# A change to a kernel

A Trainium2 kernel in raw Bass. Each change is traced through the code before it is run; then its result is given, and at the end why.

## The inputs

From the reference program:

~~~python
kernel_name = 'mk_decoder_preln_d1_seqx_r8_92eac3'
~~~

The reference program's inputs, by name, type and shape:

~~~text
x: float32 [16, 256, 128]
ctx_1024: float32 [16, 64, 128]
mask_BxSxS2_ik1: int32 [16, 256, 64]
L0_attn_W_q: float32 [128, 128]
L0_attn_W_k: float32 [128, 128]
L0_attn_W_v: float32 [128, 128]
L0_attn_W_out: float32 [128, 128]
L0_xattn_Wq: float32 [1024, 128]
L0_xattn_bq: float32 [1024]
L0_xattn_Wk: float32 [1024, 128]
L0_xattn_bk: float32 [1024]
L0_xattn_Wv: float32 [1024, 128]
L0_xattn_bv: float32 [1024]
L0_xattn_Wo: float32 [128, 1024]
L0_xattn_bo: float32 [128]
L0_ffn_w_router: float32 [8, 128]
L0_ffn_w1: float32 [8, 512, 128]
L0_ffn_b1: float32 [8, 512]
L0_ffn_w2: float32 [8, 128, 512]
L0_ffn_b2: float32 [8, 128]
~~~

## The kernel

This version passes the check below. Parts that the changes do not touch are left out, as marked.

~~~python
from contextlib import ExitStack
import concourse.bass as bass
import concourse.mybir as mybir
import numpy as np
F32, F32R, BF16 = mybir.dt.float32, mybir.dt.float32r, mybir.dt.bfloat16
I32, U32 = mybir.dt.int32, mybir.dt.uint32
ALU, ACT, AX = mybir.AluOpType, mybir.ActivationFunctionType, mybir.AxisListType
P = 128
NB, S, D = 16, 256, 128
ST = S // P
NH, DK = 16, 8
T2, DX = 64, 64
NX = 16
NPAIR = NX // 2
NE, FF = 8, 512
# ... lines 16 to 22 left out
MASKED = -1e20
SCALE_A, SCALE_B = DK ** -0.5, DX ** -0.5
# ... lines 25 to 27 left out
GROUPS = (10, 6)
FIRST = tuple(sum(GROUPS[:g]) for g in range(len(GROUPS)))
# ... lines 30 to 32 left out
NT = tuple((n * 2 * S - NE) // TN + NE for n in GROUPS)
TILE0 = tuple(sum(NT[:g]) for g in range(len(GROUPS) + 1))
TILES = [(g, i) for g in range(len(GROUPS)) for i in range(NT[g])]
TMAX = max(NT)
BESIDE = {11: 3, 12: 4, 13: 4, 14: 5, 15: 5}
NW = 4
WARM = {"turn_x2": {j: 8 for j in range(5, 11)}, "rank": {j: 8 for j in range(0, 5)}, "turn_p": {j: 8 for j in range(0, 11)}}
LATE = sum(BESIDE.values())
NL = 2 * NW
AHEAD = NL - 2
NX_IN = 5
COMBINED = {}
COMBINED_LATE = {30: 0, 31: 1, 32: 2, 33: 3, 34: 4, 35: 5, 36: 6, 38: 7, 40: 8, 42: 9}
SPLIT = {j: (j,) for j in range(NE)}
UNITS = {j: (2 * j + 6, 2 * j + 7) for j in range(-1, 5)}
EVENTS = (
    "const_p const_v const_k_ones const_ones const_ident_b query_side const_query fold_ps fold_hi fold_lo spread vec_ps vec_rows turn_vec_ps "
    "wqk_split ctx_split b2_parts vecs bv_cols ubias_ps ubias key_ps key_kept val_ps val_dve "
    "tri estride "
    "rstd_a xn turn_x xt xt_hi xt_lo qk_ps part0 rest part1 part2 "
    "v_ps v_cols max_ps max_a turn_max neg2 max_kept key_sc probs pv "
# ... lines 54 to 60 stand in the diff
LOADS = (
    "wqk xk_xq xb ctx xv_xo wv_wo bo_wr_b2 w1 w1_out b2_out a_out_0 a_out_1 u_out_0 u_out_1 x parts_out stacks_0 stacks_1 max_rows a_in "
    "mask_in u_in scatter zero tile_0 tile_1 tile_2 tile_3 late_0 late_1 late_2 late_3 y_out_0 y_out_1 gather_0 gather_1 out "
).split()
class Waits:
    def __init__(self, eng, sem):
        self.eng, self.sem, self.passed = eng, sem, {}
    def wait_ge(self, event, count):
        if count > self.passed.get(event, 0):
            self.passed[event] = count
            self.eng.wait_ge(self.sem[event], count)
class Ring:
    def __init__(self, space, freed):
        self.space, self.freed, self.user, self.place = space, freed, {}, {}
        self.order = list(range(len(space)))
    def take(self, pe, kind, *at):
        n = self.order.pop(0)
# ... lines 78 to 92 left out
    def at(self, kind, *at):
        return self.place[(kind, *at)]
def f32(ap):
    return ap.bitcast(F32)
def build(nc, x, ctx_t, mask, attn_w, xq, xk, xv, xo, xbias, bo, w_router, w1, w2, b2, out):
    with ExitStack() as stack:
        program(nc, stack, x, ctx_t, mask, attn_w, xq, xk, xv, xo, xbias, bo, w_router, w1, w2, b2, out)
def program(nc, stack, x, ctx_t, mask, attn_w, xq, xk, xv, xo, xbias, bo, w_router, w1, w2, b2, out):
    def sb(name, shape, dt=F32):
        return stack.enter_context(nc.sbuf_tensor(name, shape, dt))
# ... lines 103 to 106 left out
    a_all = dram("a_all", [NB, P, NX * T2], F32)
    u_all = dram("u_all", [NB, P, NPAIR * D], F32)
# ... lines 109 to 129 left out
    q_stack, k_stack = ([sb(f"{c}_stack_{n}", [P, NH // 2, S], BF16) for n in range(2)] for c in "qk")
    max_a = sb("max_a", [P, ST, NH])
    max_parts, max_rest = sb("max_parts", [P, ST, NPIECE, NH], BF16), sb("max_rest", [P, ST, NH])
    max_rows = sb("max_rows", [NPIECE * NH, S], BF16)
    probs = [sb(f"probs{n}", [P, 4, S]) for n in range(NPROB)]
    o_cols, rec_a, attn = sb("o_cols", [P, 4, S]), sb("rec_a", [P, ST, NH]), sb("attn", [P, ST, NH, DK])
    attn_t = sb("attn_t", [P, S])
    x2, xn2 = sb("x2", [P, ST, D]), sb("xn2", [P, ST, D])
    x2_bo = [sb(f"x2_bo_{n}", [P, ST, D]) for n in range(2)]
    x2t_hi, x2t_lo = sb("x2t_hi", [P, S], F32R), sb("x2t_lo", [P, S], F32R)
    stats_b, moments_b = sb("stats_b", [P, 2, ST, 6]), sb("moments_b", [P, 2, ST, 2])
    rstd_b = sb("rstd_b", [P, 2, ST])
    buffer0, buffer1 = sb("buffer0", [P, 4, 1024]), sb("buffer1", [P, 4, 1024])
    a_b, u_b = buffer0[:, 0, :], buffer0[:, 1, :].rearrange("p (q d) -> p q d", d=D)
    s_b = buffer1[:, 0:2, :].rearrange("p m (h t) -> p m h t", h=NX)
    p_t = buffer1[:, 2:4, :].rearrange("p a n -> p (a n)").rearrange("p (q s) -> p q s", q=NPAIR)
    a_hi, a_lo = sb("a_hi", [P, NX * T2], F32R), sb("a_lo", [P, NX * T2], F32R)
# ... lines 147 to 154 stand in the diff
    pos, base, sel = sb("pos", [P, ST, NE]), sb("base", [P, NE]), sb("sel", [P, ST, 2, NE])
    slot_f, slots = sb("slot_f", [P, NB, ST * 2]), sb("slots", [P, NB, ST * 2], U32)
    estride = sb("estride", [P, len(GROUPS), NE])
    tri, iota_t, iota_ti = sb("tri", [P, NE, NE]), sb("iota_t", [P, TMAX]), sb("iota_ti", [P, TMAX], I32)
    count, tiles_i = sb("count", [P, NE], I32), sb("tiles_i", [P, NE], I32)
    tiles, before_p, before = sb("tiles", [P, NE]), sb("before_p", [P, NE, NE]), sb("before", [P, NE])
    ge, skipped_p = sb("ge", [P, TMAX, NE]), sb("skipped_p", [P, TMAX, NE])
    expert_f, skipped, x_at_f = sb("expert_f", [P, TMAX]), sb("skipped", [P, TMAX]), sb("x_at_f", [P, TMAX])
    table = [sb(f"table_{g}", [1, 2, NT[g]], I32) for g in range(len(GROUPS))]
    zero_at = [sb(f"zero_at_{g}", [1, NE], I32) for g in range(len(GROUPS))]
    moved, y_slot_f = sb("moved", [P, NE]), sb("y_slot_f", [P, max(GROUPS) * ST * 2])
    moved_p, y_slots = sb("moved_p", [P, max(GROUPS) * ST * 2, NE]), sb("y_slots", [P, NB, ST * 2], U32)
    nothing = sb("nothing", [P, TN // P, D])
    b2p = [sb(f"b2p_{n}", [NPIECE, D], BF16) for n in range(NW)]
    setup_or_hidden, ctx_r = sb("setup_or_hidden", [P, 4 * 1024 + 16]), sb("ctx_r", [P, 2 * NB * T2], F32R)
    taken = 0
    def part_of(shared, size):
        nonlocal taken
        taken += size
        return shared[:, taken - size:taken]
    w1_t = [part_of(fold_gh, 2 * FF) for n in range(NW)]
# ... lines 176 to 184 left out
    ctx = part_of(setup_or_hidden, NB * T2)
    taken = 0
    ctx_hi, ctx_lo = part_of(ctx_r, NB * T2), part_of(ctx_r, NB * T2)
    x3_all = fold_w[:, :].rearrange("p (b m d) -> p b m d", b=NB, m=ST)
# ... lines 189 to 209 left out
    sem = {n: nc.alloc_semaphore(n) for n in EVENTS}
    sem.update({n: nc.alloc_semaphore(f"dma_{n}") for n in LOADS})
    def inside(b):
        return 0 <= b < NB
    def first_of(b):
        return b in FIRST
    def last_of(b):
        return b + 1 in FIRST or b + 1 == NB
# ... lines 218 to 229 left out
    def tile_at(j, k):
        before_it = sum(BESIDE.get(i, 0) for i in range(j))
        return before_it + k if k < BESIDE.get(j, 0) else None
    big = Ring([big0, big1, sums], {
# ... lines 234 to 237 left out
        "max": lambda b, u: [("max_a", 8 * b + u + 1)],
        "key": lambda b, u: [("probs", 8 * b + u + 1)],
        "xs": lambda b, m: [("masked", 2 * b + m + 1)],
        "up": lambda t: [("gelu", t + 1)],
        "sums": lambda b: [("o_cols", b + 1)],
    })
    small = Ring([small0, small1], {
        "vec": lambda: [("vec_rows", 1)],
        "turn_vec": lambda: [("vecs", 1)],
        "turn_x": lambda b: [("xt_lo", b + 1)],
        "qk": lambda b: [("rest", b + 1)],
        "v": lambda b: [("v_cols", b + 1)],
        "turn_max": lambda b: [("max_kept", b + 1)],
        "turn_o": lambda b, m: [("attn", 2 * b + m + 1)],
        "turn_attn": lambda b: [("attn_t", b + 1)],
        "proj": lambda b: [("x2", b + 1)],
        "turn_x2": lambda b: [("x2t_lo", b + 1)],
# ... lines 255 to 262 stand in the diff
    def tensor_program(eng):
        pe = Waits(eng, sem)
        def three_passes(out, w_hi, w_lo, x_hi, x_lo, start=True):
            eng.matmul(out, w_hi, x_hi, start=start, stop=False)
            eng.matmul(out, w_hi, x_lo, start=False, stop=False)
            return eng.matmul(out, w_lo, x_hi, start=False, stop=True)
        def for_scores(b, m):
            return big.at("xs", b, m) if ("xs", b, m) in big.place else big.take(pe, "xs", b, m)
        def warm(b, step):
            if not inside(b) or b - 1 not in WARM[step]:
                return
            ps = for_scores(b, 0)
            for _ in range(WARM[step][b - 1]):
                eng.matmul(ps[:, 0:2 * P], wqk_hi[:, 0, :], wqk_hi[:, :, :].rearrange("p c n -> p (c n)"),
                           start=True, stop=True)
        def fold(k, left, right):
            pe.wait_ge("xk_xq" if k < 2 else "xv_xo", 32)
# ... lines 280 to 347 left out
        def values(b):
            if not inside(b):
                return
            pe.wait_ge("wv_wo", 16)
            pe.wait_ge("xt", b + 1)
            ps = small.take(pe, "v", b)
            for m in range(ST):
                last = eng.matmul(ps[:, m * P:(m + 1) * P], xt[b % 2][:, m * P:(m + 1) * P], wv_wo[:, 0, :],
                                  start=True, stop=True)
            last.then_inc(sem["v_ps"], 1)
# ... lines 358 to 500 left out
        def route(b):
# ... lines 502 to 505 left out
            ps = small.take(pe, "route", b)
# ... lines 507 to 509 left out
            last.then_inc(sem["route"], 1)
        def rank(b):
# ... lines 512 to 515 left out
            pe.wait_ge("chosen", b + 1)
            ps = small.take(pe, "rank", b)
            steps = [(0, earlier, 0), (1, ones_b, 0), (1, earlier, 1), (2, ones_b, 0), (2, ones_b, 1)]
            for n, (to, w, m) in enumerate(steps):
                for k in range(2):
                    last = eng.matmul(ps[:, to * NE:(to + 1) * NE], w[:, :], one_hot[:, b, m, k, :],
                                      start=(k == 0 and (n == 0 or steps[n - 1][0] != to)),
                                      stop=(k == 1 and (n + 1 == len(steps) or steps[n + 1][0] != to)))
            last.then_inc(sem["rank"], 1)
        def down(t):
            if t is None:
                return
            pe.wait_ge("gelu", t + 1)
            ps = small.take(pe, "down", t)
            for m in range(TN // P):
                eng.matmul(ps[:, m * D:(m + 1) * D], ones_b[0:NPIECE, :], b2_of(t), start=True, stop=False)
                for f in range(FB):
# ... lines 533 to 539 stand in the diff
            max_scores(a - 1 + 1, 5)
            times_v(a - 1, 7)
            max_scores(a - 1 + 1, 6)
            if j == -4:
                fold(0, fxk, fxq)
                fold(1, fxk, fxq)
            values(a - 1 + 1)
            turn_o(bb)
            turn_s(t[0])
            max_scores(a - 1 + 1, 7)
            if j == -2:
                for n in range(4):
                    key_side(n)
                    value_side(n)
            turn_x3(d - 1)
            turn_s(t[1])
            turn_attn(bb)
# ... lines 557 to 560 left out
            project(bb)
# ... lines 562 to 565 left out
            route(c)
# ... lines 567 to 576 left out
            warm(bb, "turn_x2")
            turn_x2(bb)
            down(t[1])
            warm(bb, "rank")
            rank(c)
            warm(bb, "turn_p")
# ... lines 583 to 585 left out
            cross_scores(bb, 0)
# ... lines 587 to 589 left out
            cross_scores(bb + 1 - 1, 1)
# ... lines 591 to 620 left out
        first = sum(BESIDE.values())
        turn_s(first)
        for t in range(first, len(TILES)):
            if t + 1 < len(TILES):
# ... lines 625 to 628 left out
        down(len(TILES) - 1)
    def scalar_program(eng):
# ... lines 631 to 747 left out
        def exp_b(b, m):
# ... lines 749 to 751 left out
            eng.activation(s_b[:, m, :, :], s_b[:, m, :, :], ACT.Exp, scale=SCALE_B).then_inc(sem["exp_b"], 1)
        def keep_x3t(b):
            if not inside(b):
                return
            ac.wait_ge("route", b)
# ... lines 757 to 770 left out
            ac.wait_ge("up", t + 1)
            ps = big.at("up", t)
            for f in range(FB):
                last = eng.activation(hidden[t % 2][:, f, :], ps[:, f * TN:(f + 1) * TN], ACT.Gelu,
                                      bias=w2_of(t)[:, FB * D + f:FB * D + f + 1])
            last.then_inc(sem["gelu"], 1)
        def keep_y(t):
            if t is None:
                return
            g, i = TILES[t]
            ac.wait_ge(f"y_out_{t % 2}", 16 * (t // 2))
            ac.wait_ge("down", t + 1)
            eng.activation(y[t % 2][:, :, :].rearrange("p m d -> p (m d)"), small.at("down", t)[:, 0:TN // P * D],
                           ACT.Copy).then_inc(sem["y"], 1)
            ac.wait_ge("y", t + 1)
            eng.dma_start(y_dram[g][i * TN:(i + 1) * TN, :].rearrange("(n p) d -> p n d", p=P),
                          y[t % 2][:, :, :]).then_inc(sem[f"y_out_{t % 2}"], 16)
# ... lines 788 to 794 stand in the diff
            keep_x3t(d - 1 + 1 - 1)
            if j == -2:
                for n in range(4):
                    key_keep(n)
            keep_s(t[1])
            keep_attn_t(bb)
            keep_a(bb - 1 + 1)
            for n in UNITS.get(j, ())[0:1]:
                key_keep(n)
            keep_max(a)
            keep_s(t[2])
            gelu(t[0])
            keep_s(t[3])
            gelu(t[1])
            keep_xt(l)
            apply_x2(bb)
            keep_y(t[0])
            keep_x2t(bb)
# ... lines 813 to 838 left out
            keep_o(bb + 1)
# ... lines 840 to 842 left out
            for b in COMBINED.get(j - 1, ()) if j < NB else ():
                store_out(b)
        first = sum(BESIDE.values())
        stored = [b for j in COMBINED if j + 1 >= NB for b in COMBINED[j]]
        keep_s(first)
        for t in range(first, len(TILES)):
            if t + 1 < len(TILES):
# ... lines 850 to 855 left out
            if t - 2 in COMBINED_LATE:
                store_out(COMBINED_LATE[t - 2])
        keep_y(len(TILES) - 1)
        for t in range(len(TILES) - 2, len(TILES)):
            if t in COMBINED_LATE:
                store_out(COMBINED_LATE[t])
    def vector_program(eng):
        ve = Waits(eng, sem)
        def constants():
# ... lines 865 to 882 left out
            eng.tensor_tensor(tri[:, :, :], iota8[:, :].unsqueeze(2).to_broadcast([P, NE, NE]),
                              iota8[:, :].unsqueeze(1).to_broadcast([P, NE, NE]), ALU.is_ge).then_inc(sem["tri"], 1)
            for g in range(len(GROUPS)):
                eng.tensor_scalar(estride[:, g, :], iota8[:, :], float(STRIDE[g]), None, ALU.mult).then_inc(
# ... lines 887 to 908 left out
        def query_side():
            ve.wait_ge("xk_xq", 32)
            eng.tensor_tensor(fxq[:, :, 0:D - 1], fxq[:, :, 0:D - 1],
                              fxq[:, :, D - 1:D].to_broadcast([P, NPAIR, D - 1]), ALU.subtract).then_inc(
# ... lines 913 to 916 left out
        def spread_biases():
# ... lines 918 to 923 left out
            eng.tensor_copy(bv_cols[:, :, :], xb[:, 2, :].unsqueeze(2).to_broadcast([P, NPAIR, P])).then_inc(
# ... lines 925 to 979 left out
                return
            m, h0 = u // 4, 4 * (u % 4)
            ve.wait_ge("neg2", b)
            ve.wait_ge("max_ps", 8 * b + u + 1)
            eng.tensor_reduce(max_a[:, m, h0:h0 + 4].rearrange("p (a half) -> p half a", half=2), big.at("max", b, u)[:, :].rearrange(
                "p (half a t) -> p half a t", half=2, a=2), AX.X, ALU.max).then_inc(sem["max_a"], 1)
        def split_max(b):
            if not inside(b):
                return
            ve.wait_ge("turn_max", b)
            ve.wait_ge("max_a", 8 * (b + 1))
            eng.tensor_scalar(max_parts[:, :, 0, :], max_a[:, :, :], -1.0, None, ALU.mult).then_inc(sem["neg_step"], 1)
            ve.wait_ge("neg_step", 3 * b + 1)
            eng.scalar_tensor_tensor(max_rest[:, :, :], max_a[:, :, :], -1.0, max_parts[:, :, 0, :], ALU.mult,
                                     ALU.subtract).then_inc(sem["neg_step"], 1)
            ve.wait_ge("neg_step", 3 * b + 2)
            eng.tensor_copy(max_parts[:, :, 1, :], max_rest[:, :, :]).then_inc(sem["neg_step"], 1)
# ... lines 997 to 1010 stand in the diff
            if not inside(b):
                return
            for m in range(ST):
                ve.wait_ge("turn_o", 2 * b + m + 1)
                cols = small.at("turn_o", b, m)[:, :].rearrange("p (h w) -> p h w", w=32)
                eng.reciprocal(rec_a[:, m, :], cols[:, :, DK]).then_inc(sem["rec_a"], 1)
                ve.wait_ge("rec_a", 2 * b + m + 1)
                eng.tensor_tensor(attn[:, m, :, :], cols[:, :, 0:DK],
                                  rec_a[:, m, :].unsqueeze(2).to_broadcast([P, NH, DK]), ALU.mult).then_inc(
                    sem["attn"], 1)
        def norm_b(src, k, b):
            ve.wait_ge("x2" if k == 0 else "x3", b + 1)
            for m in range(ST):
                last = eng.bn_stats(stats_b[:, k, m, :], src[:, m, :])
            last.then_inc(sem[f"moments_{k + 2}"], 1)
            ve.wait_ge(f"moments_{k + 2}", 2 * b + 1)
            for m in range(ST):
# ... lines 1028 to 1045 left out
        def masked(b, m):
# ... lines 1047 to 1049 left out
            ve.wait_ge("mask", b + 1)
# ... lines 1051 to 1053 left out
            eng.tensor_tensor(s_b[:, m, :, :], big.at("xs", b, m)[:, :].rearrange("p (h t) -> p h t", h=NX),
                              mask_neg[:, m, :].unsqueeze(1).to_broadcast([P, NX, T2]), ALU.add).then_inc(
                sem["masked"], 1)
            ve.wait_ge("masked", 2 * b + m + 1)
# ... lines 1058 to 1064 left out
        def invert_sums(b):
# ... lines 1066 to 1068 left out
            ve.wait_ge("any_step", b + 1)
            eng.reciprocal(rec_b[:, :, :], rec_b[:, :, :]).then_inc(sem["rec_step"], 1)
            ve.wait_ge("rec_step", 2 * b + 1)
            eng.scalar_tensor_tensor(rec_b[:, :, :], any_b[:, :].unsqueeze(2).to_broadcast([P, ST, NX]), 0.0,
                                     rec_b[:, :, :], ALU.is_equal, ALU.mult).then_inc(sem["rec_step"], 1)
# ... lines 1074 to 1077 left out
            ve.wait_ge("xo_ps", b)
            ve.wait_ge("turn_p", 4 * b + k + 1)
            eng.tensor_copy(p_t[:, q0:q0 + 4, m * P:(m + 1) * P],
                            small.at("turn_p", b, k)[:, :].rearrange("p (q s) -> p q s", q=4)).then_inc(sem["p_t"], 1)
        def cross_residual(b):
            if not inside(b):
                return
            ve.wait_ge("x2_bo", b + 1)
            ve.wait_ge("xo_ps", b + 1)
            ve.wait_ge("ubias_ps", 2)
            eng.tensor_tensor(x3_all[:, b, :, :], small.at("xo", b)[:, 0:S].rearrange("p (m d) -> p m d", m=ST),
                              x2_bo[b % 2][:, :, :], ALU.add).then_inc(sem["x3"], 1)
            ve.wait_ge("rstd_3", 4 * b)
            norm_b(x3_all[:, b, :, :], 1, b)
        def choose(b):
            if not inside(b):
                return
# ... lines 1095 to 1113 stand in the diff
                return
            g = GROUP_OF[b]
            so_far = estride[:, g, :] if first_of(b) else base[:, :]
            if first_of(b) and g:
                ve.wait_ge("zero_at", g)
            ve.wait_ge("base", b)
            ve.wait_ge("rank", b + 1)
            ps = small.at("rank", b)
            eng.tensor_tensor(pos[:, :, :], ps[:, 0:ST * NE].rearrange("p (m e) -> p m e", m=ST),
                              so_far.unsqueeze(1).to_broadcast([P, ST, NE]), ALU.add).then_inc(sem["slot_step"], 1)
            ve.wait_ge("slot_step", 3 * b + 1)
            eng.tensor_tensor(base[:, :], ps[:, ST * NE:(ST + 1) * NE], so_far, ALU.add).then_inc(sem["base"], 1)
            eng.tensor_tensor(sel[:, :, :, :], one_hot[:, b, :, :, :],
                              pos[:, :, :].unsqueeze(2).to_broadcast([P, ST, 2, NE]), ALU.mult).then_inc(sem["slot_step"], 1)
            ve.wait_ge("slot_step", 3 * b + 2)
            eng.tensor_reduce(slot_f[:, b, :], sel[:, :, :, :].rearrange("p m k e -> p (m k) e"), AX.X,
                              ALU.add).then_inc(sem["slot_step"], 1)
            ve.wait_ge("slot_step", 3 * b + 3)
            eng.tensor_copy(slots[:, b, :], slot_f[:, b, :]).then_inc(sem["slot"], 1)
            if last_of(b):
                make_table(g)
        def make_table(g):
            n = NT[g]
            def by_tile(experts):
                return experts.unsqueeze(1).to_broadcast([P, n, NE])
            ve.wait_ge("base", FIRST[g] + GROUPS[g])
            eng.tensor_copy(zero_at[g][:, :], base[0:1, :]).then_inc(sem["zero_at"], 1)
            eng.scalar_tensor_tensor(count[:, :], base[:, :], float(TN - 1), estride[:, g, :], ALU.add,
                                     ALU.subtract).then_inc(sem["table_step"], 1)
            ve.wait_ge("table_step", 15 * g + 1)
            eng.tensor_scalar(tiles_i[:, :], count[:, :], TN.bit_length() - 1, None, ALU.logical_shift_right).then_inc(
                sem["table_step"], 1)
            ve.wait_ge("table_step", 15 * g + 2)
            eng.tensor_copy(tiles[:, :], tiles_i[:, :]).then_inc(sem["table_step"], 1)
            ve.wait_ge("table_step", 15 * g + 3)
            eng.tensor_tensor(before_p[:, :, :], tri[:, :, :], tiles[:, :].unsqueeze(1).to_broadcast([P, NE, NE]),
                              ALU.mult).then_inc(sem["table_step"], 1)
# ... lines 1151 to 1153 left out
            eng.tensor_tensor(ge[:, 0:n, :], iota_t[:, 0:n].unsqueeze(2).to_broadcast([P, n, NE]), by_tile(before[:, :]),
# ... lines 1155 to 1157 left out
            eng.tensor_tensor(skipped_p[:, 0:n, :], ge[:, 0:n, :], by_tile(tiles[:, :]), ALU.mult).then_inc(
# ... lines 1159 to 1165 left out
            eng.scalar_tensor_tensor(x_at_f[:, 0:n], expert_f[:, 0:n], float(STRIDE[g] // TN), skipped[:, 0:n], ALU.mult,
# ... lines 1167 to 1174 left out
            eng.scalar_tensor_tensor(moved[:, :], moved[:, :], float(TN), estride[:, g, :], ALU.mult,
                                     ALU.subtract).then_inc(sem["table_step"], 1)
            ve.wait_ge("table_step", 15 * g + 15)
            at = slice(FIRST[g], FIRST[g] + GROUPS[g])
            rows = GROUPS[g] * ST * 2
            eng.tensor_tensor(moved_p[:, 0:rows, :], one_hot[:, at, :, :, :].rearrange("p b m k e -> p (b m k) e"),
                              moved[:, :].unsqueeze(1).to_broadcast([P, rows, NE]), ALU.mult).then_inc(
# ... lines 1182 to 1187 left out
        def split_s(t):
            if t is None:
                return
            ve.wait_ge("up", t - 1)
            ve.wait_ge("xs_hi", t + 1)
            eng.tensor_tensor(xs_lo[t % 2], small.at("turn_s", t)[:, 0:TN], f32(xs_hi[t % 2]),
                              ALU.subtract).then_inc(sem["xs_lo"], 1)
        def split_late(t):
            ve.wait_ge(*loaded_in(t))
            ve.wait_ge("up", t + 1 - NW)
            eng.tensor_copy(w1_t[t % NW][:, 0:FF], w1_late[(t - LATE) % NL]).then_inc(sem["w1_late"], 1)
            ve.wait_ge("w1_late", 2 * (t - LATE) + 1)
            eng.tensor_tensor(w1_t[t % NW][:, FF:2 * FF], w1_late[(t - LATE) % NL], f32(w1_t[t % NW][:, 0:FF]),
                              ALU.subtract).then_inc(sem["w1_late"], 1)
        def combine(b):
            ve.wait_ge("gate_2", b + 1)
            ve.wait_ge(f"gather_{b % 2}", 64 * (b // 2 + 1))
            for k in range(2):
                if k:
                    ve.wait_ge("combine_0", b + 1)
                for m in range(ST):
                    last = eng.scalar_tensor_tensor(x3_all[:, b, m, :], yb[b % 2][:, 2 * m + k, :],
# ... lines 1210 to 1216 stand in the diff
            max_keep(a - 1 + 1, 5)
            max_keep(a - 1 + 1, 6)
            normalise(bb)
            split_s(t[0])
            max_keep(a - 1 + 1, 7)
            split_s(t[1])
            split_max(a - 1 + 1)
            if j == -2:
                for n in range(4):
                    value_keep(n)
            sum_p(d, 1)
            residual(bb)
            for n in UNITS.get(j, ())[0:1]:
                value_keep(n)
            invert_sums(d)
            split_s(t[2])
            choose(c)
            split_s(t[3])
            norm_a(l + 1 - 1 + 1)
            if j == -4:
                query_side()
                split_wqk()
                spread_biases()
                keep_fold(0)
                keep_fold(1)
            if j == -4:
                split_ctx()
                keep_vectors()
# ... lines 1245 to 1251 stand in the diff
                value_keep(n)
            keep_p(d, 1)
            max_keep(a + 1, 0)
            keep_p(d, 3)
            masked(d + 1, 0)
            split_s(t[4])
            for b in COMBINED.get(j, ()):
                combine(b)
            split_s(t[5])
            masked(d + 1, 1)
            max_keep(a + 1, 1)
            rest_qk(l)
            max_keep(a + 1, 2)
            max_keep(a + 1, 3)
            cross_residual(d + 1 - 1)
            if j == -4:
                keep_fold(2)
# ... lines 1269 to 1282 stand in the diff
            eng.memset(ident[:, :], 0.0).then_inc(sem["const_p"], 1)
            po.wait_ge("const_p", 1)
            eng.affine_select(out=ident[:, :], in_=ident[:, :], compare_op=ALU.not_equal, fill=1.0, base=0,
                              pattern=[[-1, P]], channel_multiplier=1).then_inc(sem["const_p"], 1)
            po.wait_ge("const_p", 2)
            eng.tensor_copy(ident_b[:, :], ident[:, :]).then_inc(sem["const_ident_b"], 1)
            eng.iota(iota_i[:, :], pattern=[[1, NE]], base=0, channel_multiplier=0).then_inc(sem["const_p"], 1)
            eng.memset(spread[:, :], 0.0).then_inc(sem["const_p"], 1)
            eng.iota(iota_ti[:, :], pattern=[[1, TMAX]], base=0, channel_multiplier=0).then_inc(sem["const_p"], 1)
            po.wait_ge("const_ones", 1)
            eng.affine_select(out=earlier[:, :], in_=ones_b[:, :], compare_op=ALU.is_gt, fill=0.0, base=0,
                              pattern=[[1, P]], channel_multiplier=-1).then_inc(sem["const_p"], 1)
        def root_a(b):
            if not inside(b):
                return
            po.wait_ge("const_v", 6)
            po.wait_ge("moments_a", 2 * b + 2)
            po.wait_ge("xn", b)
            eng.tensor_tensor(rstd_a[:, :], moments_a[:, :, 1], eps_col[:, :], ALU.add).then_inc(sem["rstd_a"], 1)
            eng.tensor_tensor(shift_a[:, :], moments_a[:, :, 0], minus_one[:, :], ALU.mult).then_inc(sem["rstd_a"], 1)
            po.wait_ge("rstd_a", 4 * b + 1)
            eng.tensor_tensor(rstd_a[:, :], rstd_a[:, :], minus_half[:, :], ALU.pow).then_inc(sem["rstd_a"], 1)
            po.wait_ge("rstd_a", 4 * b + 3)
            eng.tensor_tensor(shift_a[:, :], shift_a[:, :], rstd_a[:, :], ALU.mult).then_inc(sem["rstd_a"], 1)
        def split_rest(b):
# ... lines 1308 to 1310 left out
            po.wait_ge("parts_out", 96 * b)
            po.wait_ge("rest", b + 1)
            eng.tensor_copy(part[1], rest[:, :]).then_inc(sem["part1"], 1)
            po.wait_ge("part1", b + 1)
            eng.tensor_tensor(part[2], rest[:, :], part[1], ALU.subtract).then_inc(sem["part2"], 1)
        def root_b(b, k):
            if not inside(b):
                return
            po.wait_ge(f"moments_{k + 2}", 2 * b + 2)
            po.wait_ge(f"xn{k + 2}", b)
            eng.tensor_tensor(rstd_b[:, k, :], moments_b[:, k, :, 1], eps_col[:, :], ALU.add).then_inc(
                sem[f"rstd_{k + 2}"], 1)
            eng.tensor_tensor(shift_b[:, k, :], moments_b[:, k, :, 0], minus_one[:, :], ALU.mult).then_inc(
                sem[f"rstd_{k + 2}"], 1)
            po.wait_ge(f"rstd_{k + 2}", 4 * b + 1)
            eng.tensor_tensor(rstd_b[:, k, :], rstd_b[:, k, :], minus_half[:, :], ALU.pow).then_inc(
                sem[f"rstd_{k + 2}"], 1)
            po.wait_ge(f"rstd_{k + 2}", 4 * b + 3)
            eng.tensor_tensor(shift_b[:, k, :], shift_b[:, k, :], rstd_b[:, k, :], ALU.mult).then_inc(
                sem[f"rstd_{k + 2}"], 1)
        def rest_a(b):
            if not inside(b):
                return
            po.wait_ge("xs_ps", 2 * b)
            po.wait_ge("a_hi", b + 1)
            eng.tensor_tensor(a_lo[:, :], a_b, f32(a_hi[:, :]), ALU.subtract).then_inc(sem["a_lo"], 1)
        def add_bo(b):
            if not inside(b):
                return
            po.wait_ge("bo_wr_b2", 48)
            po.wait_ge("x3", b - 1)
# ... lines 1342 to 1347 stand in the diff
            po.wait_ge("max_b", 2 * b + m + 1)
            eng.tensor_tensor(s_b[:, m, :, :], s_b[:, m, :, :],
                              max_b[:, m, :].unsqueeze(2).to_broadcast([P, NX, T2]), ALU.subtract).then_inc(
                sem["sub_b"], 1)
        def weigh_p(b, m):
            if not inside(b):
                return
            po.wait_ge("rec_step", 2 * b + 2)
            eng.tensor_tensor(s_b[:, m, :, :], s_b[:, m, :, :],
                              rec_b[:, m, :].unsqueeze(2).to_broadcast([P, NX, T2]), ALU.mult).then_inc(sem["p_b"], 1)
        def weigh_experts(b):
            if not inside(b):
                return
            po.wait_ge("choose_step", 2 * b + 1)
            eng.tensor_tensor(gate[:, 0, :], top_v[:, :, 1], top_v[:, :, 0], ALU.subtract).then_inc(sem["gate_step"], 1)
            po.wait_ge("gate_step", 4 * b + 1)
            eng.tensor_tensor(gate[:, 1, :], euler[:, :], gate[:, 0, :], ALU.pow).then_inc(sem["gate_step"], 1)
            po.wait_ge("gate_step", 4 * b + 2)
            eng.tensor_tensor(gate[:, 0, :], gate[:, 1, :], one[:, :], ALU.add).then_inc(sem["gate_step"], 1)
            po.wait_ge("gate_step", 4 * b + 3)
            eng.tensor_tensor(gates[:, b, 0, :], gate[:, 0, :], minus_one[:, :], ALU.pow).then_inc(sem["gate_step"], 1)
            po.wait_ge("gate_step", 4 * b + 4)
            eng.tensor_tensor(gates[:, b, 1, :], gate[:, 1, :], gates[:, b, 0, :], ALU.mult).then_inc(sem["gate_2"], 1)
        def scatter(b):
            if not inside(b):
                return
            po.wait_ge("slot", b + 1)
            po.wait_ge("scatter", 64 * b)
# ... lines 1376 to 1379 left out
                                           xn3[b % 2][:, m, :], None, bounds_check=NE * STRIDE[GROUP_OF[b]] - 1,
                                           oob_is_err=True).then_inc(sem["scatter"], 16)
        def gather(b):
            po.wait_ge("y_slot", GROUP_OF[b] + 1)
            for k in range(2):
                po.wait_ge(f"y_out_{k}", 16 * ((TILE0[GROUP_OF[b] + 1] + 1 - k) // 2))
            po.wait_ge("combine", b - 1)
            for at in range(2 * ST):
                eng.indirect_dma_start(yb[b % 2][:, at, :], None, y_dram[GROUP_OF[b]],
                                       bass.IndirectOffsetOnAxis(ap=y_slots[:, b, at:at + 1], axis=0),
                                       bounds_check=NT[GROUP_OF[b]] * TN - 1, oob_is_err=True).then_inc(
                    sem[f"gather_{b % 2}"], 16)
        def split_w1(e):
            po.wait_ge("w1", 16 * (e + 1))
            po.wait_ge("w1_out", 16 * e)
            eng.tensor_copy(w1_split[:, 0:FF], w1_raw[:, :]).then_inc(sem["w1_split"], 1)
            po.wait_ge("w1_split", 2 * e + 1)
# ... lines 1397 to 1409 stand in the diff
            root_a(l + 1 - 1 + 1)
            for b in COMBINED.get(j, ()):
                gather(b)
            scatter(c + 1 - 1)
            sub_max(d + 1, 0)
            weigh_experts(c + 1 - 1)
            split_rest(l + 1 - 1)
            sub_max(d + 1, 1)
            root_b(d + 1 - 1, 1)
        for t in range(sum(BESIDE.values()), len(TILES)):
            if t in COMBINED_LATE:
                gather(COMBINED_LATE[t])
        for b in range(FIRST[-1], NB):
            gather(b)
    def sync_program(eng):
        sp = Waits(eng, sem)
        def load(name, dst, src):
# ... lines 1427 to 1433 left out
        def store_parts(b):
# ... lines 1435 to 1440 left out
            for n in range(NPIECE, 0, -1):
                eng.dma_start(parts_dram[b % 2][0, to:to + n].rearrange("k p s -> p k s"), parts[:, 0:n, 0, :]).then_inc(
                    sem["parts_out"], 16)
                eng.dma_start(parts_dram[b % 2][1, to:to + n].rearrange("k p s -> p k s"),
                              parts[:, NPIECE - n, 1, :].unsqueeze(1).to_broadcast([P, n, S])).then_inc(
# ... lines 1446 to 1459 left out
        def load_keys(b):
# ... lines 1461 to 1466 left out
            sp.wait_ge("mask", b)
            eng.dma_start(mask_i[:, :, :], mask[b].rearrange("(n p) t -> p n t", p=P)).then_inc(sem["mask_in"], 16)
# ... lines 1469 to 1498 left out
        def load_tile(t):
            g, i = TILES[t]
# ... lines 1501 to 1505 left out
            sp.wait_ge("scatter", 64 * (FIRST[g] + GROUPS[g]))
# ... lines 1507 to 1509 left out
            if t >= LATE:
                sp.wait_ge("pv", 8 * NB)
                sp.wait_ge("turn_o", 2 * NB)
# ... lines 1513 to 1524 left out
            eng.dma_start(b2_of(t), b2_dram[bass.ds(expert * NPIECE, NPIECE), :]).then_inc(sem[event], 16)
        loaded, begun, done = 0, -1, 0
        def load_tiles(end):
            nonlocal loaded
            while loaded < min(end, len(TILES)) and TILES[loaded][0] <= begun:
                load_tile(loaded)
                loaded += 1
        def tile_step(t, ahead=NW):
            nonlocal done
            if t is None:
                return
            done = t + 1
            load_tiles(done + ahead)
        def store_out(b):
            sp.wait_ge("combine", b + 1)
            eng.dma_start(out[b].rearrange("(n p) d -> p n d", p=P), x3_all[:, b, :, :]).then_inc(sem["out"], 16)
        def begin_group(g):
            nonlocal begun
# ... lines 1543 to 1549 stand in the diff
            for e in SPLIT.get(j, ()):
                load_w1(e)
            load_x(l + 1)
            if j == -4:
                load("wqk", wqk_raw[:, :, :], attn_w[:, 0:2, :])
                load("xk_xq", fxk, xk)
                load("xk_xq", fxq, xq)
                load("xb", xb[:, :, :], xbias)
                load("ctx", ctx[:, :], ctx_t)
                load("xv_xo", fxv, xv)
                load("xv_xo", fxo, xo)
                load("wv_wo", wv_wo[:, :, :], attn_w[:, 2:4, :])
                load("bo_wr_b2", bo_all[:, :], bo.partition_broadcast(P))
                load("bo_wr_b2", wr[:, :], w_router)
                load("bo_wr_b2", b2_sb[:, :], b2)
            load_stacks(l - 1 + 1 - 1)
            if j == 1:
                sp.wait_ge("b2_parts", 4)
# ... lines 1568 to 1576 left out
            load_keys(bb + 1)
# ... lines 1578 to 1590 left out
        for t in range(sum(BESIDE.values()), len(TILES)):
            tile_step(t, AHEAD)
        for b in range(FIRST[-1], NB):
            store_out(b)
        sp.wait_ge("out", 16 * NB)
# ... lines 1596 to 1601 left out
def kernel(x, ctx_1024, mask_BxSxS2_ik1, L0_attn_W_q, L0_attn_W_k, L0_attn_W_v, L0_attn_W_out, L0_xattn_Wq,
# ... lines 1603 to 1609 left out
    arrays = {
        "x": A(x),
        "ctx_t": A(ctx_1024).reshape(NB * T2, D).T,
        "mask": A(mask_BxSxS2_ik1),
# ... lines 1614 to 1630 left out
    out = nc.dram_tensor("out", (NB, S, D), F32, kind="ExternalOutput").ap()
    build(nc, *aps.values(), out)
    r = run_bass_kernel_spmd(nc, [arrays], core_ids=[0])
    return r.results[0]["out"]
~~~

## The check

Each version is built for the chip and then run in the instruction-level simulator with its race detector on. The run must end, and the outputs must be finite and agree with the reference within bounds. A version can fail by a data race, a semaphore race, a deadlock, NaN or inf, wrong values, a read of memory that it has not written, or a refusal by the build. The simulator fills memory that was never written with NaN and refuses most reads of bytes that still belong to an earlier tile. The race detector takes semaphore waits and drains, with what follows from them, as order. Queue order serves between TensorE's matmuls and transposes, except in the row-tile case below; on another engine it does not order a compute instruction's write after an earlier compute instruction's read, whatever the distance. It also counts as data races, when nothing orders them, two engines on one PSUM bank and 32-partition quadrant, reads included; two matmuls from different row tiles of one tiling mode into one bank and quadrant; and two Pool instructions in which different Q7 cores both read or both write the same 16 partitions, the cores being counted from each operand's start partition. A wait on an engine's compute instruction covers its earlier compute instructions. Most reads of SBUF or PSUM bytes last written under another tensor's name are refused, padding included.

## Change 1, to the kernel above

~~~diff
--- before.py
+++ after.py
@@ -54,7 +54,7 @@
     "mask a_hi a_lo "
     "o_cols turn_o rec_a attn turn_attn attn_t proj x2 x2_bo rstd_2 rstd_3 xn2 turn_x2 x2t_hi x2t_lo "
     "xs_ps masked max_b sub_b exp_b sum_b p_b turn_p p_t p_t_act xo_ps x3 xn3 turn_x3 x3t "
-    "route logits gate_2 chosen rank base slot "
+    "route gate_2 chosen rank base slot "
     "neg_step rec_step w1_split zero_at table_step y_slot_step y_slot slot_step choose_step gate_step any_step moments_a moments_2 moments_3 "
     "w1_late turn_s xs_hi xs_lo up gelu down y combine_0 combine "
 ).split()
@@ -147,8 +147,7 @@
     mask_i, mask_neg, any_b = sb("mask_i", [P, ST, T2], I32), sb("mask_neg", [P, ST, T2]), sb("any_b", [P, ST])
     max_b, rec_b = sb("max_b", [P, ST, NX]), sb("rec_b", [P, ST, NX])
     xn3, x3t = [sb(f"xn3_{n}", [P, ST, D]) for n in range(2)], sb("x3t", [P, S])
-    logits, top_v = sb("logits", [P, ST, NE]), sb("top_v", [P, ST, NE])
-    top_i = sb("top_i", [P, ST, NE], U32)
+    top_v = sb("top_v", [P, ST, NE])
     gate, gates = sb("gate", [P, 2, ST]), sb("gates", [P, NB, 2, ST])
     one_hot = sb("one_hot", [P, NB, ST, 2, NE], BF16)
     earlier, ones_b = sb("earlier", [P, P], BF16), sb("ones_b", [P, P], BF16)
@@ -255,8 +254,8 @@
         "turn_p": lambda b, k: [(("p_t_act", "p_t")[k % 2], 2 * b + k // 2 + 1)],
         "xo": lambda b: [("x3", b + 1)],
         "turn_x3": lambda b: [("x3t", b + 1)],
-        "route": lambda b: [("logits", b + 1)],
-        "rank": lambda b: [("base", b + 1)],
+        "route": lambda b: [("chosen", b + 1)],
+        "rank": lambda b: [("slot_step", 3 * b + 2)],
         "turn_s": lambda t: [("xs_lo", t + 1)],
         "down": lambda t: [("y", t + 1)],
     })
@@ -533,7 +532,7 @@
                     last = eng.matmul(ps[:, m * D:(m + 1) * D], hidden[t % 2][:, f, m * P:(m + 1) * P],
                                       w2_of(t)[:, f * D:(f + 1) * D], start=False, stop=(f == FB - 1))
             last.then_inc(sem["down"], 1)
-        for j in range(-5, NB + 4):
+        for j in range(-6, NB + 5):
             l, a, bb, d, c = j + 4, j + 2, j + 1, j, j - 1
             t = [tile_at(j, k) for k in range(6)]
             times_v(a - 1, 6)
@@ -788,7 +787,7 @@
         def store_out(b):
             ac.wait_ge("combine", b + 1)
             eng.dma_start(out[b].rearrange("(n p) d -> p n d", p=P), x3_all[:, b, :, :]).then_inc(sem["out"], 16)
-        for j in range(-5, NB + 5):
+        for j in range(-6, NB + 5):
             l, a, bb, d, c = j + 4, j + 2, j + 1, j, j - 1
             t = [tile_at(j, k) for k in range(6)]
             keep_s(t[0])
@@ -997,14 +996,10 @@
             ve.wait_ge("neg_step", 3 * b + 3)
             eng.tensor_tensor(max_parts[:, :, 2, :], max_rest[:, :, :], max_parts[:, :, 1, :], ALU.subtract).then_inc(
                 sem["neg2"], 1)
-        def mask_keep(b):
-            if not inside(b):
-                return
-            ve.wait_ge("masked", 2 * b)
-            ve.wait_ge("rec_step", 2 * b)
-            ve.wait_ge("mask_in", 16 * (b + 1))
-            eng.tensor_scalar(mask_neg[:, :, :], mask_i[:, :, :], 0.0, MASKED / SCALE_B, ALU.is_equal,
-                              ALU.mult).then_inc(sem["mask"], 1)
+        def any_keep(b):
+            if not inside(b):
+                return
+            ve.wait_ge("rec_step", b)
             ve.wait_ge("mask", b + 1)
             eng.tensor_reduce(any_b[:, :], mask_neg[:, :, :], AX.X, ALU.max).then_inc(sem["any_step"], 1)
         def normalise(b):
@@ -1095,19 +1090,18 @@
             ve.wait_ge("gate_2", b)
             ve.wait_ge("chosen", b)
             ve.wait_ge("route", b + 1)
-            eng.tensor_copy(logits[:, :, :].rearrange("p m e -> p (m e)"), small.at("route", b)[:, 0:ST * NE]).then_inc(
-                sem["logits"], 1)
-            ve.wait_ge("logits", b + 1)
+            ps = small.at("route", b)
+            logits, top_i = (ps[:, k * ST * NE:(k + 1) * ST * NE].rearrange("p (m e) -> p m e", m=ST) for k in range(2))
             for m in range(ST):
                 last = eng.max(top_v[:, m, :], logits[:, m, :])
             last.then_inc(sem["choose_step"], 1)
             ve.wait_ge("choose_step", 2 * b + 1)
             for m in range(ST):
-                last = eng.max_index(top_i[:, m, :], top_v[:, m, :], logits[:, m, :])
+                last = eng.max_index(top_i[:, m, :].bitcast(U32), top_v[:, m, :], logits[:, m, :])
             last.then_inc(sem["choose_step"], 1)
             ve.wait_ge("choose_step", 2 * b + 2)
             eng.tensor_tensor(one_hot[:, b, :, :, :], iota8[:, :].unsqueeze(1).unsqueeze(1).to_broadcast([P, ST, 2, NE]),
-                              top_i[:, :, 0:2].unsqueeze(3).to_broadcast([P, ST, 2, NE]), ALU.is_equal).then_inc(
+                              top_i[:, :, 0:2].bitcast(U32).unsqueeze(3).to_broadcast([P, ST, 2, NE]), ALU.is_equal).then_inc(
                 sem["chosen"], 1)
         def give_slots(b):
             if not inside(b):
@@ -1210,7 +1204,7 @@
                                                     gates[:, b, k, m:m + 1], x3_all[:, b, m, :], ALU.mult, ALU.add)
                 last.then_inc(sem["combine" if k else "combine_0"], 1)
         constants()
-        for j in range(-5, NB + 3):
+        for j in range(-6, NB + 5):
             l, a, bb, d, c = j + 4, j + 2, j + 1, j, j - 1
             t = [tile_at(j, k) for k in range(6)]
             max_keep(a - 1 + 1, 4)
@@ -1245,7 +1239,7 @@
             split_xt(l)
             if j == 0:
                 split_b2()
-            mask_keep(bb)
+            any_keep(bb)
             split_x2(bb)
             give_slots(c)
             for n in UNITS.get(j, ())[1:2]:
@@ -1269,14 +1263,13 @@
                 keep_fold(3)
                 keep_value_bias()
             sum_p(d + 1, 0)
-            if j == NB:
-                for t_ in range(sum(BESIDE.values()), len(TILES)):
-                    split_s(t_)
-                    split_late(t_)
-                    if t_ in COMBINED_LATE:
-                        combine(COMBINED_LATE[t_])
-                for b in range(FIRST[-1], NB):
-                    combine(b)
+        for t in range(sum(BESIDE.values()), len(TILES)):
+            split_s(t)
+            split_late(t)
+            if t in COMBINED_LATE:
+                combine(COMBINED_LATE[t])
+        for b in range(FIRST[-1], NB):
+            combine(b)
     def gpsimd_program(eng):
         po = Waits(eng, sem)
         def constants():
@@ -1342,6 +1335,14 @@
             po.wait_ge("x2", b + 1)
             eng.tensor_tensor(x2_bo[b % 2][:, :, :], x2[:, :, :], bo_all[:, :].unsqueeze(1).to_broadcast([P, ST, D]),
                               ALU.add).then_inc(sem["x2_bo"], 1)
+        def mask_keep(b):
+            if not inside(b):
+                return
+            po.wait_ge("masked", 2 * b)
+            po.wait_ge("any_step", b)
+            po.wait_ge("mask_in", 16 * (b + 1))
+            eng.tensor_scalar(mask_neg[:, :, :], mask_i[:, :, :], 0.0, MASKED / SCALE_B, ALU.is_equal,
+                              ALU.mult).then_inc(sem["mask"], 1)
         def sub_max(b, m):
             if not inside(b):
                 return
@@ -1397,13 +1398,13 @@
             eng.tensor_tensor(w1_split[:, FF:2 * FF], w1_raw[:, :], f32(w1_split[:, 0:FF]),
                               ALU.subtract).then_inc(sem["w1_split"], 1)
         constants()
-        for j in range(-5, NB + 4):
+        for j in range(-6, NB + 5):
             l, a, bb, d, c = j + 4, j + 2, j + 1, j, j - 1
             t = [tile_at(j, k) for k in range(6)]
             for e in SPLIT.get(j, ()):
                 split_w1(e)
+            mask_keep(bb)
             rest_a(bb)
-            root_b(bb, 0)
             weigh_p(d, 0)
             add_bo(bb + 1 - 1)
             weigh_p(d + 1 - 1, 1)
@@ -1543,7 +1544,7 @@
             zero_behind(g)
             begun = g
             load_tiles(done + NW)
-        for j in range(-5, NB + 3):
+        for j in range(-6, NB + 5):
             l, a, bb, d, c = j + 4, j + 2, j + 1, j, j - 1
             t = [tile_at(j, k) for k in range(6)]
             store_parts(l - 1 + 1 - 1)
~~~

### Trace

1. The diff, in order.
 - EVENTS loses "logits".
 - The SBUF tensors logits and top_i are dropped; top_v stays.
 - The small ring's release for "route" becomes chosen b+1, and for "rank" it becomes slot_step 3b+2.
 - The loops of the five engine programs now run over range(-6, NB + 5).
 - Vector mask_keep becomes any_keep; its rec_step wait goes from 2*b to b.
 - choose reads logits from the PSUM tile and puts top_i in its columns 16 to 31.
 - Vector's tail over late tiles moves from `if j == NB` to after the loop.
 - mask_keep is defined on Pool and called there after split_w1.
 - `root_b(bb, 0)` is removed from the Pool loop.
 - The sync loop range is extended.

2. Loop ranges. At j=-6, l=-2, a=-4, bb=-5, d=-6 and c=-7. The printed stages test inside(b) and return. UNITS starts at -1, SPLIT at 0, and the `j == -4` and `j == -2` blocks are unaffected. At j=20, tile_at finds BESIDE.get(20, 0) = 0 and gives None. Are trips doubled anywhere? Each batch is still met once per stage, so the extra trips are empty as far as printed.

3. Vector's tail. Before, it ran at the end of trip 16. Trips 17 and 18 had c = 16 and 17, d = 17 and 18, all outside. COMBINED is empty. The tail now runs after those empty trips, following give_slots(15) at j=16 as before. This closes.

4. choose in PSUM. ps columns 0 to 15 are written by route; top_i takes columns 16 to 31 of the same tile, 4-byte words. `eng.max` has one PSUM input. `max_index` reads SBUF top_v and PSUM logits, and writes U32, a 4-byte dtype, which the Trainium skill's PSUM page requires for VectorE writes. The one_hot compare has SBUF iota8 and one PSUM input, within that page's limit of one. top_i is written by max_index before `ve.wait_ge("choose_step", 2 * b + 2)` and then read. The tile's new release, chosen b+1, comes with the last reader of top_i. Could TensorE retake the slot too early? No: chosen is incremented by that last compare. Unseen waits on the dropped "logits" event cannot be checked.

5. rank release at 3b+2. The increments per batch are pos (3b+1), sel (3b+2), slot_f (3b+3). The base add reads `ps[:, ST * NE:(ST + 1) * NE]` and is issued before sel. A wait on sel's increment covers Vector's earlier instructions, so base's read is covered. For b=0 the value is 2, for b=15 it is 47. Closes.

6. mask_keep on Pool. It writes mask_neg after masked 2*b (both readers of batch b-1), any_step b (the reduce of batch b-1) and mask_in 16*(b+1). Does it form a cycle? Batch 0 is at j=-1, with mask_in raised by load_keys(0) at sync trip j=-2. Batch 1 at j=0 needs masked 2 and any_step 1, which Vector issues in trip -1: masked(d+1=0, m) and any_keep(0). Sync's wait `mask, b` for its next load is raised by the Pool instruction that read mask_i. The operands are SBUF with immediates. No cycle from these lines.

7. any_keep with rec_step b. invert_sums raises rec_step twice per batch, and the second instruction is the one that reads any_b. For b=1, in trip j=0, the wait is rec_step 1, already passed inside invert_sums(0); the any_b read is the increment to 2. Is the write ordered after the read? From j=1 to j=14, choose(c) lies between and waits on its own choose_step, a later Vector instruction, which covers the earlier read. At j=0, c=-1 and choose is skipped; norm_a(5) and split_b2 lie between, and their waits are left out. So a race at b=1 is possible but not shown.

8. The removed root_b(bb, 0). The Pool loop is printed from split_w1 to `root_b(d + 1 - 1, 1)`, and the only remaining call has k=1. root_b increments `sem[f"rstd_{k + 2}"]`, so now only rstd_3 is raised. With k=0 it was the writer of rstd_b[:, 0, :] and shift_b[:, 0, :], with four increments of rstd_2 per batch. Is there another place that does it? The Vector hunks add no such work, mask_keep touches only mask_neg, and the Scalar hunk alters only a range. EVENTS keeps rstd_2.

9. Who waits? apply_x2 and residual have their bodies left out. norm_b(src, 0, b) still produces moments_b[:, 0], which nobody in the Pool program turns into rstd any more. The printed sibling is cross_residual, with `ve.wait_ge("rstd_3", 4 * b)` before norm_b with k=1; the matching guard for k=0 would be rstd_2 at 4*b, which is 4 for b=1. The normalised xn2 of batch 0 needs rstd_b and shift_b of k=0, written on Pool and read on another engine, so that read must follow an increment of rstd_2 in the earlier, race-free version, unless a later Pool event stood in for it. rstd_2 stays at 0 for the whole run.

10. Consequence. The reader of rstd_b[:, 0] stops at batch 0, j=-1. Then xn2 is not made, turn_x2 on TensorE has no input, and the later cross-attention stages wait in turn. TensorE, Scalar, Vector, Pool and sync all come to a stop. Without such a wait, the read would be of never-written bytes instead, but the event rstd_2 exists to guard it.

11. Weighing. The loss of rstd_2's only printed producer holds on every schedule and is met at the first batch. The weaker rec_step wait is only possible and comes at batch 1. The remaining edits close on printed lines. The forecast is a hang on rstd_2; an uninitialised read is the less likely form.

Verdict before the run: it deadlocks (chance of passing: 3 in 100).

### Result

The version deadlocked.

~~~text
DeadlockException: Deadlock detected!
simulate(): machine quiescent with 10 timeline(s) still parked — deadlock:
  Core 0: ACT is stuck at I-5681 (Activation, kernel.py:655): rstd_2 (Sem160) is 0 and must be >= 4. Nothing found on this core adds to it.
  Core 0: SP is stuck at I-11093 (DMACopy, kernel.py:1480): key_kept (Sem122) is 5 and must be >= 6. ACT I-5690 (Activation, kernel.py:638) would add 1, but comes 7 instructions after I-5681, where ACT is stuck; 10 more instructions would add to it.
  Core 0: PE is stuck at I-475 (EventSemaphore, just before kernel.py:437): xn2 (Sem162) is 0 and must be >= 1. ACT I-5682 (Activation, kernel.py:655) would add 1, but comes 1 instruction after I-5681, where ACT is stuck; 15 more instructions would add to it.
  Core 0: PL is stuck at I-9828 (TensorTensor, kernel.py:1350): max_b (Sem168) is 0 and must be >= 1. DVE I-7644 (TensorReduce, kernel.py:1053) would add 1, but comes 6 instructions after I-7634, where DVE is stuck; 31 more instructions would add to it.
  Core 0: DVE is stuck at I-7634 (TensorTensor, kernel.py:1040): x2t_hi (Sem164) is 0 and must be >= 1. ACT I-5684 (Activation, kernel.py:737) would add 1, but comes 2 instructions after
~~~

## Trying a fix

Steps 8 to 10 found it: with `root_b(bb, 0)` gone nothing raises rstd_2, so ACT's wait for 4 at I-5681 never passes. PE (xn2), DVE (x2t_hi) and SP (key_kept) queue behind ACT, and PL (max_b) behind DVE; the DVE line is cut.

~~~diff
--- before.py
+++ after.py
@@ -1406,4 +1406,5 @@
             mask_keep(bb)
             rest_a(bb)
+            root_b(bb, 0)
             weigh_p(d, 0)
             add_bo(bb + 1 - 1)
~~~

The call again gives four rstd_2 increments per batch, in its old place behind `rest_a(bb)`. `mask_keep(bb)` now stands ahead of it, but waits only for the previous batch's masked and any_step and for mask_in, so no cycle appears. The remaining risk is `any_keep` with rec_step b at batch 1, where order likely rests on the left-out waits of `norm_a(5)`. The PSUM edits to `choose` were not reached by the stopped run, but close on printed lines. Chance of passing: 83 in 100.

The patched version passed the check.

The run confirms that the restored call lets every wait pass and that the outputs agree with the reference; the patched version was not run on a chip. The patch cures the fault: it puts back a deleted producer, and the only waits that come with it are those that `root_b(bb, 0)` had before the change. It gives up the deletion of `root_b(bb, 0)` and keeps the other edits. `any_keep` keeps its weak rec_step wait, so naming norm_a(5) as its likely order remains a guess at left-out lines.

## Why change 1 failed

The deciding rule is from the code and the message: a wait for a count that no instruction raises cannot pass. Before the change, the k=0 call in the Pool loop protected these lines, since root_b picks its semaphore by k and the other call serves k=1 alone.

A chip would hang too: the Trainium skill's page on debugging hangs lists an unsatisfiable set of semaphore waits as a cause (not run).

The trace in hindsight. The verdict before the run was right. Step 8 decided it by finding that the only remaining root_b call has k=1.

Steps 9 and 10 rested on left-out lines: the bodies of apply_x2 and residual. The message settles that an Activation waits on rstd_2, so the hang rather than the unwritten read came about. It also confirms PE starved of xn2, as step 10 said.

Step 4's doubt about unseen waits on the dropped "logits" event is settled: the first run shows that the program builds, and the patched version ran to its end.

Step 7's possible race, from `ve.wait_ge("rec_step", b)`, could not be judged from the stopped run. The patched version keeps that line and passed with the race detector on, so no race was found there. At batch 1 the line itself adds no order, since `invert_sums(0)` has already passed that count; the order then comes from other waits, likely among the left-out ones. Waiting for `2 * b` would count the increment of the instruction that reads any_b and make the order plain at the line itself.

To carry over. When a change removes a call to a helper that picks its semaphore by an argument, check for each argument value whether another call still raises that semaphore to the count its waits need.
